# A change to a kernel

A Trainium2 kernel in raw Bass. Each change is traced through the code before it is run; then its result is given, and at the end why.

## The inputs

From the reference program:

~~~python
kernel_name = 'mk_macaron_d1_jaxref_r8_4f4652'
~~~

The reference program's inputs, by name, type and shape:

~~~text
L0_attn_x: float32 [4, 256, 256]
L0_attn_Wr: float32 [256, 256]
L0_attn_Wk: float32 [256, 256]
L0_attn_Wv: float32 [256, 256]
L0_attn_Wg: float32 [256, 256]
L0_attn_Wo: float32 [256, 256]
L0_attn_time_decay: float32 [16, 16]
L0_attn_time_first: float32 [16, 16]
L0_attn_tm_k: float32 [256]
L0_attn_tm_v: float32 [256]
L0_attn_tm_r: float32 [256]
L0_attn_tm_g: float32 [256]
L0_attn_ln_w: float32 [256]
L0_attn_ln_b: float32 [256]
L0_ffn_gate_weight: float32 [16, 256]
L0_ffn_e_score_correction_bias: float32 [16]
L0_ffn_gate_proj: float32 [16, 176, 256]
L0_ffn_up_proj: float32 [16, 176, 256]
L0_ffn_down_proj: float32 [16, 256, 176]
L0_ffn_shared_gate_w: float32 [352, 256]
L0_ffn_shared_up_w: float32 [352, 256]
L0_ffn_shared_down_w: float32 [256, 352]
~~~

## The kernel

This version passes the check below. Parts that the changes do not touch are left out, as marked.

~~~python
from contextlib import ExitStack
import concourse.bass as bass
import numpy as np
from concourse import mybir
F32 = mybir.dt.float32
F32R = mybir.dt.float32r
ALU = mybir.AluOpType
ACT = mybir.ActivationFunctionType
AX_X = mybir.AxisListType.X
P = 128
BATCH, SEQ, C = 4, 256, 256
TOKENS = BATCH * SEQ
HALVES = 2
N = TOKENS // HALVES
HB = BATCH // HALVES
K = C // P
HEADS, D = 16, 16
E, I, GROUPS, TOP_GROUPS, TOP_K, N_SHARED = 16, 176, 4, 2, 6, 2
ROUTE_SCALE = 2.5
EPS = 1e-5
SHARED_TILES = -(-I * N_SHARED // P)
EXPERT_TILES = E * I // P
TILES = SHARED_TILES + EXPERT_TILES
PASSES = 2 * HALVES
STEPS = PASSES * TILES
WCOLS = 2 * K * P + C
TT = N // P
UNITS = K * D
RAW, GR, DR = 3, 3, 5
BR, IR = 2, 3
CR = 3
# ... lines 32 to 38 stand in the diff
C_PAR = C_RSTG + TT * GROUPS
# ... lines 40 to 58 stand in the diff
    with ctx:
        def sb(name, shape, dt=F32):
            return ctx.enter_context(nc.sbuf_tensor(name, shape, dt))
        def pb(name, shape):
            return ctx.enter_context(nc.psum_tensor(name, shape, F32))
# ... lines 64 to 71 stand in the diff
        bias = cst[:, C_BIAS:C_BIAS + E]
        def par(name, k):
            at = C_PAR + K * PARAMS.index(name) + k
            return cst[:, at:at + 1]
        eps = sb("eps", [P, 1])
        lam = sb("lam", [P, K])
        decay = sb("decay", [P, K])
        decay_t = sb("decay_t", [P, K, N])
        early = sb("early", [P, (2 + PR) * N])
        assert (2 + PR) * N == 5 * K * C
        aw_raw = early[:].rearrange("p (m k c) -> p m k c", m=5, k=K)
        aw_hi = sb("aw_hi", [P, 5, K, C], F32R)
        aw_lo = sb("aw_lo", [P, 5, K, C], F32R)
# ... lines 85 to 110 left out
        ha = sb("ha", [P, K, N])
        hf = ha
        xx = sb("xx", [P, K, N])
        xm = sb("xm", [P, 2, K, N])
        xc, sq = xm[:, 0], xm[:, 1]
# ... lines 116 to 123 left out
        ysb = xm[:, 0]
        Y = pb("Y", [P, K, N])
# ... lines 126 to 128 left out
        A = [pb("A0", [P, N]), pb("A1", [P, N])]
        c_loaded, aw_loaded = sem("c_loaded"), sem("aw_loaded")
        cb_loaded = [sem(f"cb_loaded{i}") for i in range(CR)]
        comb_stored = sem("comb_stored")
# ... lines 133 to 145 stand in the diff
        g_done, u_done, down_done = sem("g_done"), sem("u_done"), sem("down_done")
        sil_done, up_done, scaled_done = sem("sil_done"), sem("up_done"), sem("scaled_done")
        in_hi_done, in_lo_done, ffn_added = sem("in_hi_done"), sem("in_lo_done"), sem("ffn_added")
        logits_done, tanh_done, route_step, comb_done, comb_tr, comb_t_done = (
            sem(n) for n in ("logits_done", "tanh_done", "route_step", "comb_done", "comb_tr", "comb_t_done"))
        xx_done, xm_done, xm_hi_done, xm_lo_done, proj_mm, proj_out = (
            sem(n) for n in ("xx_done", "xm_done", "xm_hi_done", "xm_lo_done", "proj_mm", "proj_out"))
        gate_sig, ruk_done, r_masked, diag_mm, diag_v = (
            sem(n) for n in ("gate_sig", "ruk_done", "r_masked", "diag_mm", "diag_v"))
        vb_loaded = [sem(f"vb_loaded{i}") for i in range(VR)]
        kv_done, scan_done, rs_done, red_done, o_added, o_gated = (
            sem(n) for n in ("kv_done", "scan_done", "rs_done", "red_done", "o_added", "o_gated"))
        og_hi_done, og_lo_done, wo_mm, y_out, z_step, att_added = (
            sem(n) for n in ("og_hi_done", "og_lo_done", "wo_mm", "y_out", "z_step", "att_added"))
        out_stored = sem("out_stored")
        block = ctx.enter_context(nc.Block())
        def half_x(half):
            return x[:, :, half * N:(half + 1) * N]
        cb_count = {x: ((x % TILES - SHARED_TILES + 1) * P - 1) // I - (x % TILES - SHARED_TILES) * P // I + 1
                    for x in range(STEPS) if x % TILES >= SHARED_TILES}
        def cb_value(s):
            slot = experts_before(s) % CR
            return 16 * sum(c for x, c in cb_count.items() if x <= s and experts_before(x) % CR == slot)
        def over_k(ap):
            return ap.unsqueeze(1).broadcast_to([P, K, N])
# ... lines 171 to 174 left out
        def slots_of(p, t):
            if p not in (1, 2) or not AT_UNITS <= t < AT_OUT:
                return ()
            first = (t - AT_UNITS) * SLOTS_PER_STEP
            return tuple(n for n in range(first, first + SLOTS_PER_STEP) if n < SLOTS)
        @block.sync
        def _(sp):
# ... lines 182 to 192 left out
            def pieces(s):
                first = (s % TILES - SHARED_TILES) * P
                at = first
                while at < first + P:
# ... lines 197 to 199 left out
                    at = end
            def load_cb(s):
# ... lines 202 to 214 left out
                if n >= CR:
                    sp.wait_ge(scaled_done, n - CR + 1)
                for e, lo, hi in pieces(s):
                    sp.dma_start(cb[lo:hi, n % CR, :], comb_d[e:e + 1, :].broadcast_to([hi - lo, N])).then_inc(
                        cb_loaded[n % CR], 16)
            for s in range(STEPS + V_AHEAD):
                load_cb(s - CB_AHEAD)
                vp, vt = divmod(s - V_AHEAD, TILES)
                if vp in (1, 2) and vt == AT_PREP:
                    sp.wait_ge(proj_out, K * (len(MIX) * (vp - 1) + 1))
                    for n in range(VR - 1):
                        load_vb(vp - 1, n)
                for n in slots_of(vp, vt):
                    load_vb(vp - 1, n + VR - 1)
                if s >= STEPS:
                    continue
                if s >= RAW:
                    sp.wait_ge(w_lo_done, s - RAW + 1)
                    sp.wait_ge(d_lo_done, s - RAW + 1)
                sp.dma_start(w_raw[:, s % RAW, :], w_d[s % TILES]).then_inc(w_loaded[s % RAW], 16)
                if s == 1:
                    sp.dma_start(half_x(1), x_d[:, :, N:TOKENS]).then_inc(x_loaded[1], 16)
                if s == 2:
                    sp.dma_start(aw_raw, aw_d).then_inc(aw_loaded, 16)
# ... lines 239 to 249 stand in the diff
            pool.wait_ge(dt_set, 1)
            starts = decay_t[:].rearrange("p k (b t) -> p (k b) t", t=SEQ)[:, :, 0:1]
            nc.gpsimd.memset(starts, 0.0).then_inc(dt_set, 1)
            def split_w(s):
# ... lines 254 to 257 left out
                nc.gpsimd.tensor_tensor(w_lo[:, s % GR, :], w_raw[:, s % RAW, 0:GU],
                                        w_hi[:, s % GR, :].bitcast(F32), ALU.subtract).then_inc(w_lo_done, 1)
            def scale(s):
# ... lines 261 to 263 left out
                nc.gpsimd.tensor_tensor(sil[:, s % BR, :], sil[:, s % BR, :], cb[:, n % CR, :],
                                        ALU.mult).then_inc(scaled_done, 1)
# ... lines 266 to 275 left out
            def slot(a, n):
                n -= READ_LAG
                i = UNITS * a + n
                if 0 <= n < UNITS:
                    pool.wait_ge(r_masked, a + 1)
                    pool.wait_ge(scan_done, i + 1)
                    if i >= PR:
                        pool.wait_ge(red_done, i - PR + 1)
                    nc.gpsimd.tensor_tensor(rs[:, i % PR, :], proj["r"][:, n // D, :], state[:, i % SR, 0:N],
                                            ALU.mult).then_inc(rs_done, 1)
            def og_low(a):
                pool.wait_ge(og_hi_done, a + 1)
                nc.gpsimd.tensor_tensor(og_lo, og, og_hi.bitcast(F32), ALU.subtract).then_inc(og_lo_done, 1)
            split_w(0)
            split_w(1)
            for s in range(STEPS):
                p, t = divmod(s, TILES)
                a, slots = p - 1, slots_of(p, t)
                if is_expert(s):
                    scale(s)
                for n in slots[:2]:
                    slot(a, n)
                if s + 2 < STEPS:
                    split_w(s + 2)
                for n in slots[2:]:
                    slot(a, n)
                if p in (1, 2):
                    if AT_MIX <= t < AT_MIX + 2:
                        for m in (2 * (t - AT_MIX), 2 * (t - AT_MIX) + 1):
                            mix_low(a, m)
                    if t == AT_OUT - 1:
                        og_low(a)
# ... lines 308 to 328 stand in the diff
                if p >= 2:
                    act.wait_ge(u_done, (p - 1) * TILES)
                nc.scalar.copy(h_hi[:, p % 2], hf[:]).then_inc(h_hi_done, 1)
            def route(p):
                act.wait_ge(logits_done, p + 1)
                if p:
                    act.wait_ge(comb_done, p)
                nc.scalar.activation(score[:], A[0][:, 0:TT * E].rearrange("p (t e) -> p t e", t=TT),
                                     ACT.Tanh, scale=0.5).then_inc(tanh_done, 1)
            def route_out(p):
                act.wait_ge(comb_tr, p + 1)
                if p:
                    act.wait_ge(comb_stored, 16 * p)
                nc.scalar.copy(comb_t[:], A[1][0:E, :]).then_inc(comb_t_done, 1)
            def w_high(s):
                act.wait_ge(w_loaded[s % RAW], 16 * (s // RAW + 1))
                if s >= GR:
                    act.wait_ge(u_done, s - GR + 1)
                nc.scalar.copy(w_hi[:, s % GR, :], w_raw[:, s % RAW, 0:GU]).then_inc(w_hi_done, 1)
# ... lines 348 to 354 stand in the diff
                if s >= BR:
                    act.wait_ge(up_done, s - BR + 1)
                nc.scalar.activation(sil[:, s % BR, :], G[:], ACT.Silu).then_inc(sil_done, 1)
# ... lines 358 to 364 stand in the diff
                act.wait_ge(xm_done, 2 * (i + 1))
                if i >= 2:
                    act.wait_ge(proj_mm, K * (i - 1))
# ... lines 368 to 370 left out
            def project_out(a, m):
                for k in range(K):
# ... lines 373 to 377 left out
                    nc.scalar.activation(proj[MIX[m]][:, k, :], A[k][:], func,
                                         scale=0.5 if MIX[m] == "g" else 1.0).then_inc(proj_out, 1)
            def og_high(a):
                act.wait_ge(o_gated, K * (a + 1))
                nc.scalar.copy(og_hi, og).then_inc(og_hi_done, 1)
            def y_copy(a):
# ... lines 384 to 422 stand in the diff
                                project_out(a, m - 2)
                            if t < AT_MIX + 2:
                                mix_high(a, m)
                    if t == AT_OUT - 1:
# ... lines 427 to 443 stand in the diff
            def step(ins):
                steps[0] += 1
# ... lines 446 to 462 stand in the diff
                nc.vector.reciprocal(rsd[:], sd[:]).then_inc(ln_rsd, 1)
                dve.wait_ge(ln_rsd, n + 1)
                if n:
                    dve.wait_ge(ln_h, n)
# ... lines 467 to 486 stand in the diff
                nc.vector.tensor_tensor(h_lo[:, p % 2], hf[:], h_hi[:, p % 2].bitcast(F32),
                                        ALU.subtract).then_inc(h_lo_done, 1)
            def top(values, thr, k, resets, out, t1, t2, cnt):
# ... lines 490 to 495 left out
                step(nc.vector.tensor_reduce(cnt, out, AX_X, ALU.add))
                step(nc.vector.tensor_tensor_scan(t2.rearrange(flat), resets, t1.rearrange(flat), 0.0,
                                                  ALU.mult, ALU.add))
                so_far()
                step(nc.vector.tensor_tensor(t2, t2, cnt.unsqueeze(2).broadcast_to([P, TT, n]), ALU.add))
# ... lines 501 to 507 left out
            def choose_groups(p):
                dve.wait_ge(tanh_done, p + 1)
                if p:
                    dve.wait_ge(comb_done, p)
                step(nc.vector.tensor_scalar(score[:], score[:], 0.5, 0.5, ALU.mult, ALU.add))
                so_far()
                step(nc.vector.tensor_tensor(choice[:], score[:], bias.unsqueeze(1).broadcast_to([P, TT, E]),
                                             ALU.add))
                so_far()
                by_two = choice[:].rearrange("p t (g a b) -> p (t g) a b", g=GROUPS, b=2)
                step(nc.vector.tensor_tensor(pair[:, 0], by_two[:, :, :, 0], by_two[:, :, :, 1], ALU.max))
                step(nc.vector.tensor_tensor(pair[:, 1], by_two[:, :, :, 0], by_two[:, :, :, 1], ALU.min))
                so_far()
                flat4 = [g4[:, i].rearrange("p t g -> p (t g)") for i in range(8)]
                step(nc.vector.tensor_tensor(flat4[0], pair[:, 0, :, 0], pair[:, 0, :, 1], ALU.max))
                step(nc.vector.tensor_tensor(flat4[1], pair[:, 0, :, 0], pair[:, 0, :, 1], ALU.min))
                step(nc.vector.tensor_tensor(flat4[2], pair[:, 1, :, 0], pair[:, 1, :, 1], ALU.max))
                so_far()
                step(nc.vector.tensor_tensor(flat4[7], flat4[1], flat4[2], ALU.max))
                so_far()
                step(nc.vector.tensor_tensor(flat4[3], flat4[0], flat4[7], ALU.add))
                so_far()
                gs = g4[:, 3]
                a, b, c, d = (gs[:, :, i] for i in range(GROUPS))
                hi1, lo1, hi2, lo2, thr, cnt, hi, lo = (g1[:, i] for i in range(8))
                step(nc.vector.tensor_tensor(hi1, a, b, ALU.max))
                step(nc.vector.tensor_tensor(lo1, a, b, ALU.min))
                step(nc.vector.tensor_tensor(hi2, c, d, ALU.max))
                step(nc.vector.tensor_tensor(lo2, c, d, ALU.min))
                so_far()
                step(nc.vector.tensor_tensor(lo, lo1, lo2, ALU.max))
                step(nc.vector.tensor_tensor(hi, hi1, hi2, ALU.min))
                so_far()
                step(nc.vector.tensor_tensor(thr, hi, lo, ALU.max))
                so_far()
            def choose_experts(p):
                gs = g4[:, 3]
                top(gs, g1[:, 4], TOP_GROUPS, cst[:, C_RSTG:C_RSTG + TT * GROUPS], g4[:, 4], g4[:, 5],
                    g4[:, 6], g1[:, 5])
                so_far()
                in_group = g4[:, 4].rearrange("p t g -> p (t g)").unsqueeze(2).broadcast_to(
                    [P, TT * GROUPS, E // GROUPS])
                step(nc.vector.tensor_tensor(rt[:, 0].rearrange(by_expert, g=GROUPS),
                                             choice[:].rearrange(by_expert, g=GROUPS), in_group, ALU.mult))
                so_far()
                for tt in range(TT):
                    step(nc.vector.max(out=top8[:, tt, :], in_=rt[:, 0, tt, :]))
                so_far()
            def weigh_experts(p):
# ... lines 557 to 559 left out
                total, scale = g1[:, 5], g1[:, 6]
# ... lines 561 to 568 left out
                step(nc.vector.tensor_tensor(rt[:, 3], rt[:, 4], scale.unsqueeze(2).broadcast_to([P, TT, E]),
                                             ALU.mult))
# ... lines 571 to 573 left out
                nc.vector.tensor_scalar(comb[:], rt[:, 3], ROUTE_SCALE, None, ALU.mult).then_inc(comb_done, 1)
            def tile(s):
# ... lines 576 to 581 left out
                    dve.wait_ge(in_lo_done, s - BR + 1)
                nc.vector.tensor_tensor(inter[:, s % BR, :], sil[:, s % BR, :], U[:], ALU.mult).then_inc(up_done, 1)
# ... lines 584 to 603 stand in the diff
                dve.wait_ge(ln_h, NORM[f"a{a}"] + 1)
                nc.vector.tensor_tensor(x4[:, :, 1:SEQ], h4[:, :, 0:SEQ - 1], h4[:, :, 1:SEQ],
                                        ALU.subtract).then_inc(xx_done, 1)
                nc.vector.tensor_tensor(x4[:, :, 0:1], h4[:, :, 1:2], h4[:, :, 0:1],
                                        ALU.subtract).then_inc(xx_done, 1)
            def mix(a, m):
# ... lines 610 to 617 left out
                for k in range(K):
                    nc.vector.scalar_tensor_tensor(
                        out=xm[:, m % 2, k, :], in0=xx[:, k, :], scalar=par(f"tm_{MIX[m]}", k),
                        in1=ha[:, k, :], op0=ALU.mult, op1=ALU.add).then_inc(xm_done, 1)
            def before_units(a):
                dve.wait_ge(proj_out, K * len(MIX) * (a + 1))
                nc.vector.tensor_scalar(proj["g"][:], proj["g"][:], 0.5, 0.5, ALU.mult,
                                        ALU.add).then_inc(gate_sig, 1)
# ... lines 626 to 637 left out
            def add_diag(a, k):
# ... lines 639 to 644 left out
                nc.vector.tensor_tensor(og[:, k, :], ysb[:, k, :], proj["g"][:, k, :],
                                        ALU.mult).then_inc(o_gated, 1)
            def scan(a, n):
# ... lines 648 to 651 left out
                nc.vector.tensor_tensor_scan(state[:, i % SR, 1:N + 1], decay_t[:, n // D, :], kv[:, i % 2, :],
                                             0.0, ALU.mult, ALU.add).then_inc(scan_done, 1)
            def outer(a, n):
# ... lines 655 to 658 left out
                nc.vector.tensor_tensor(kv[:, i % 2, :], proj["k"][:, n // D, :], vb[:, i % VR, :],
                                        ALU.mult).then_inc(kv_done, 1)
            def slot(a, n):
                if 0 <= n - SCAN_LAG < UNITS:
                    scan(a, n - SCAN_LAG)
                if n < UNITS:
                    outer(a, n)
# ... lines 666 to 672 stand in the diff
                                            ALU.mult, ALU.add).then_inc(z_step, 1)
                dve.wait_ge(z_step, K * (a + 1))
# ... lines 675 to 688 stand in the diff
            for s in range(STEPS):
                p, t = divmod(s, TILES)
                a, slots = p - 1, slots_of(p, t)
                for n in slots[:2]:
                    slot(a, n)
                if s:
                    tile_low(s - 1)
                if s + 2 < STEPS:
# ... lines 697 to 726 stand in the diff
                            mix(a, m)
                    if t == AT_PREP - 1:
                        dve.wait_ge(dt_done, K)
# ... lines 730 to 733 left out
                    if t == AT_PREP:
                        own_value(a)
# ... lines 736 to 751 stand in the diff
        def _(pe):
            def three(out, w_h, w_l, m_h, m_l, first, last):
# ... lines 754 to 768 stand in the diff
                    for k in range(K):
                        mm = nc.tensor.matmul(A[0][:, tt * E:(tt + 1) * E], hf[:, k, tt * P:(tt + 1) * P],
                                              gate_t[:, k, :], start=(k == 0), stop=(k == K - 1))
                mm.then_inc(logits_done, 1)
            def turn_comb(p):
                pe.wait_ge(ln_turned, NORM[f"f{p}"] + 1)
                pe.wait_ge(comb_done, p + 1)
                for tt in range(TT):
                    mm = nc.tensor.transpose(A[1][0:E, tt * P:(tt + 1) * P], comb[:, tt], ident)
                mm.then_inc(comb_tr, 1)
            def gate_up(s, gu):
                p = s // TILES
                bank, done, free = ((G, g_done, sil_done), (U, u_done, up_done))[gu]
                pe.wait_ge(w_lo_done, s + 1)
                if s % TILES == 0:
                    pe.wait_ge(h_hi_done, p + 1)
                    pe.wait_ge(h_lo_done, p + 1)
                if s:
                    pe.wait_ge(free, s)
                for k in range(K):
                    at = (gu * K + k) * P
                    mm = three(bank[:], w_hi[:, s % GR, at:at + P], w_lo[:, s % GR, at:at + P],
                               h_hi[:, p % 2, k, :], h_lo[:, p % 2, k, :], k == 0, k == K - 1)
                mm.then_inc(done, 1)
            def down(s):
                p, t = divmod(s, TILES)
                pe.wait_ge(d_lo_done, s + 1)
# ... lines 796 to 807 stand in the diff
                pe.wait_ge(xm_lo_done, i + 1)
                for c in range(K):
                    if m:
                        pe.wait_ge(proj_out, K * (i - 1) + c + 1)
                    for k in range(K):
                        cols = slice(c * P, (c + 1) * P)
                        mm = three(A[c][:], aw_hi[:, m, k, cols], aw_lo[:, m, k, cols],
                                   xm_hi[:, m % 2, k, :], xm_lo[:, m % 2, k, :], k == 0, k == K - 1)
                    mm.then_inc(proj_mm, 1)
            def diag(a):
                pe.wait_ge(ruk_done, K * (a + 1))
                for k in range(K):
                    pe.wait_ge(proj_out, K * len(MIX) * (a + 1))
                    nc.tensor.matmul(A[k][:], head_ones, xx[:, k, :], start=True, stop=True).then_inc(diag_mm, 1)
            def slot(a, n):
                n -= SUM_LAG
                if not 0 <= n < UNITS:
                    return
                i = UNITS * a + n
                k, j = divmod(n, D)
                pe.wait_ge(rs_done, i + 1)
                if j == 0 and K * a + k:
                    pe.wait_ge(o_added, K * a + k)
                nc.tensor.matmul(O[:], sum_j[:, j, :], rs[:, i % PR, :], start=(j == 0),
                                 stop=(j == D - 1)).then_inc(red_done, 1)
            def out_project(a):
# ... lines 834 to 836 left out
                for c in range(K):
                    for k in range(K):
                        cols = slice(c * P, (c + 1) * P)
# ... lines 840 to 884 stand in the diff
                            pe.wait_ge(aw_lo_done, 1)
                        for m in (2 * (t - AT_MIX) - 2, 2 * (t - AT_MIX) - 1):
                            project(a, m)
                    if t == AT_PREP:
                        pe.wait_ge(sum_loaded, 16)
# ... lines 890 to 911 stand in the diff
    sums = np.zeros((P, D, P), np.float32)
    for j in range(D):
# ... lines 914 to 917 left out
def kernel(**inputs):
# ... lines 919 to 922 left out
    pad = np.zeros((SHARED_TILES * P - I * N_SHARED, C), np.float32)
    def rows(shared, routed):
        return np.concatenate([shared, pad, routed.reshape(E * I, C)])
    gate = rows(a["ffn_shared_gate_w"], a["ffn_gate_proj"]).reshape(TILES, P, K, P).transpose(0, 3, 2, 1)
    up = rows(a["ffn_shared_up_w"], a["ffn_up_proj"]).reshape(TILES, P, K, P).transpose(0, 3, 2, 1)
    down = rows(a["ffn_shared_down_w"].T, a["ffn_down_proj"].transpose(0, 2, 1)).reshape(TILES, P, C)
# ... lines 929 to 947 left out
~~~

## The check

Each version is built for the chip and then run in the instruction-level simulator with its race detector on. The run must end, and the outputs must be finite and agree with the reference within bounds. A version can fail by a data race, a semaphore race, a deadlock, NaN or inf, wrong values, a read of memory that it has not written, or a refusal by the build. The simulator fills memory that was never written with NaN and refuses most reads of bytes that still belong to an earlier tile.

## Change 1, to the kernel above

~~~diff
--- before.py
+++ after.py
@@ -32,7 +32,7 @@
 PR, VR, SR = 3, 4, 3
 DOWN_LAG = 2
 GU = 2 * K * P
-C_ONES, C_HEAD, C_IDENT, C_GATE = 0, P, 2 * P, 3 * P
+C_HEAD, C_IDENT, C_GATE = 0, P, 2 * P
 C_BIAS = C_GATE + K * E
 C_RSTE = C_BIAS + E
 C_RSTG = C_RSTE + TT * E
@@ -40,19 +40,31 @@
 PARAMS = ("time_decay", "time_first", "tm_v", "tm_k", "tm_r", "tm_g", "ln_w", "ln_b")
 C_END = C_PAR + K * len(PARAMS)
 MIX = ("v", "k", "r", "g")
-AT_SPLIT, AT_NORM_B = 5, 8
-AT_NORM_A, AT_MIX, AT_PREP, AT_UNITS = 1, 3, 6, 7
+AT_SPLIT, AT_NORM_B, AT_DECAY = 5, 8, 14
+AT_NORM_A, AT_MIX, AT_PREP, AT_UNITS = 2, 3, 6, 7
 SLOTS_PER_STEP, SCAN_LAG, READ_LAG, SUM_LAG = 3, 1, 2, 4
 SLOTS = UNITS + SUM_LAG
 V_AHEAD, CB_AHEAD = 4, 3
 AT_OUT = AT_UNITS + -(-SLOTS // SLOTS_PER_STEP)
 AT_NORM_O, AT_NORM_F = AT_OUT + 1, AT_OUT + 3
 assert AT_NORM_F + 2 < TILES
-def route_part(s, part):
-    for p, first in ((0, -1), (1, AT_NORM_B + 2), (2, TILES + AT_NORM_F + 2), (3, 2 * TILES + AT_NORM_F + 2)):
-        if s == first + part:
-            return p
-    return None
+EARLY, MIDDLE, LATE = range(3)
+def norm_places():
+    places = {"f1": ((AT_NORM_B, MIDDLE), (AT_NORM_B + 1, EARLY))}
+    for a in range(HALVES):
+        at = TILES * (a + 1)
+        places[f"a{a}"] = ((at + AT_NORM_A, EARLY), (at + AT_NORM_A, LATE))
+        places[f"o{a}"] = ((at + AT_NORM_O, EARLY), (at + AT_NORM_O, LATE))
+        places[f"f{a + 2}"] = ((at + AT_NORM_F, MIDDLE), (at + AT_NORM_F + 1, EARLY))
+    return places
+PLACES = norm_places()
+ROUTE_AT = (0, AT_NORM_B + 2, TILES + AT_NORM_F + 2, 2 * TILES + AT_NORM_F + 2)
+def means_at(s, where):
+    return [n for n in PLACES if PLACES[n][0] == (s, where)]
+def variances_at(s, where):
+    return [n for n in PLACES if PLACES[n][1] == (s, where)]
+def routed_at(s):
+    return ROUTE_AT.index(s) if s in ROUTE_AT else None
 NORM = {"f0": 0, "f1": 1, "a0": 2, "o0": 3, "f2": 4, "a1": 5, "o1": 6, "f3": 7}
 def macaron(nc, x_d, w_d, aw_d, c_d, sums_d, comb_d, out_d):
     ctx = ExitStack()
@@ -64,8 +76,8 @@
         def sem(name):
             return ctx.enter_context(nc.semaphore(name))
         cst = sb("cst", [P, C_END])
+        ones_c = sb("ones_c", [P, P])
         sum_j = sb("sum_j", [P, D, P])
-        ones_c = cst[:, C_ONES:C_ONES + P]
         head_ones = cst[:, C_HEAD:C_HEAD + P]
         ident = cst[:, C_IDENT:C_IDENT + P]
         gate_t = cst[:, C_GATE:C_GATE + K * E].rearrange("p (k e) -> p k e", k=K)
@@ -133,13 +145,13 @@
         sum_loaded = sem("sum_loaded")
         x_loaded = [sem(f"x_loaded{half}") for half in range(HALVES)]
         w_loaded = [sem(f"w_loaded{i}") for i in range(RAW)]
-        eps_set, lam_done, decay_done, dt_set, dt_done = (
-            sem("eps_set"), sem("lam_done"), sem("decay_done"), sem("dt_set"), sem("dt_done"))
+        ones_set, eps_set, lam_done, decay_done, dt_set, dt_done = (
+            sem(n) for n in ("ones_set", "eps_set", "lam_done", "decay_done", "dt_set", "dt_done"))
         state0_set = sem("state0_set")
         aw_hi_done, aw_lo_done = sem("aw_hi_done"), sem("aw_lo_done")
-        ln_mean, ln_xc, ln_sq, ln_var, ln_turned, ln_sd, ln_rsd, ln_rstd, ln_h = (
-            sem(n) for n in ("ln_mean", "ln_xc", "ln_sq", "ln_var", "ln_turned", "ln_sd", "ln_rsd",
-                             "ln_rstd", "ln_h"))
+        ln_sum, ln_mean, ln_xc, ln_sq, ln_sqsum, ln_var, ln_turned, ln_sd, ln_rsd, ln_rstd, ln_h = (
+            sem(n) for n in ("ln_sum", "ln_mean", "ln_xc", "ln_sq", "ln_sqsum", "ln_var", "ln_turned",
+                             "ln_sd", "ln_rsd", "ln_rstd", "ln_h"))
         h_hi_done, h_lo_done = sem("h_hi_done"), sem("h_lo_done")
         w_hi_done, w_lo_done, d_hi_done, d_lo_done = (
             sem(n) for n in ("w_hi_done", "w_lo_done", "d_hi_done", "d_lo_done"))
@@ -239,11 +251,13 @@
                 if s == 3:
                     sp.dma_start(sum_j[:], sums_d).then_inc(sum_loaded, 16)
             for half in range(HALVES):
-                sp.wait_ge(ffn_added, HALVES + half + 1)
-                sp.dma_start(out_d[:, :, half * N:(half + 1) * N], half_x(half)).then_inc(out_stored, 16)
-            sp.wait_ge(out_stored, 16 * HALVES)
+                for k in range(K):
+                    sp.wait_ge(ffn_added, K * (HALVES + half) + k + 1)
+                    sp.dma_start(out_d[:, k, half * N:(half + 1) * N], half_x(half)[:, k, :]).then_inc(out_stored, 16)
+            sp.wait_ge(out_stored, 16 * K * HALVES)
         @block.gpsimd
         def _(pool):
+            nc.gpsimd.memset(ones_c[:], 1.0 / C).then_inc(ones_set, 1)
             nc.gpsimd.memset(eps[:], EPS).then_inc(eps_set, 1)
             nc.gpsimd.memset(state[:, :, 0:1], 0.0).then_inc(state0_set, 1)
             nc.gpsimd.memset(decay_t[:], 1.0).then_inc(dt_set, 1)
@@ -308,21 +322,21 @@
         @block.scalar
         def _(act):
             act.dma_start(cst[:], c_d).then_inc(c_loaded, 16)
-            act.wait_ge(c_loaded, 16)
-            td = cst[:, C_PAR:C_PAR + K]
-            nc.scalar.activation(lam[:], td, ACT.Exp).then_inc(lam_done, 1)
-            act.wait_ge(lam_done, 1)
-            nc.scalar.activation(decay[:], lam[:], ACT.Exp, scale=-1.0).then_inc(decay_done, 1)
-            act.wait_ge(eps_set, 1)
+            def set_decay():
+                act.wait_ge(c_loaded, 16)
+                nc.scalar.activation(lam[:], cst[:, C_PAR:C_PAR + K], ACT.Exp).then_inc(lam_done, 1)
+                act.wait_ge(lam_done, 1)
+                nc.scalar.activation(decay[:], lam[:], ACT.Exp, scale=-1.0).then_inc(decay_done, 1)
             def norm_squares(n):
-                act.wait_ge(ln_xc, n + 1)
-                if n:
-                    act.wait_ge(ln_var, n)
-                nc.scalar.activation(sq, xc, ACT.Square).then_inc(ln_sq, 1)
+                for k in range(K):
+                    act.wait_ge(ln_xc, K * n + k + 1)
+                    nc.scalar.activation(sq[:, k, :], xc[:, k, :], ACT.Square).then_inc(ln_sq, 1)
             def norm_root(n):
                 act.wait_ge(ln_turned, n + 1)
                 if n:
                     act.wait_ge(ln_rsd, n)
+                else:
+                    act.wait_ge(eps_set, 1)
                 nc.scalar.activation(sd[:], var_t[:, :, 0], ACT.Sqrt, bias=eps[:, 0:1]).then_inc(ln_sd, 1)
             def h_high(p):
                 act.wait_ge(ln_h, NORM[f"f{p}"] + 1)
@@ -348,7 +362,7 @@
             def down_high(s):
                 act.wait_ge(w_loaded[s % RAW], 16 * (s // RAW + 1))
                 if s >= DR:
-                    act.wait_ge(down_done, s - DR + 1)
+                    act.wait_ge(down_done, K * (s - DR + 1))
                 nc.scalar.copy(d_hi[:, s % DR, :], w_raw[:, s % RAW, GU:WCOLS]).then_inc(d_hi_done, 1)
             def tile(s):
                 act.wait_ge(g_done, s + 1)
@@ -358,7 +372,7 @@
             def tile_high(s):
                 act.wait_ge(up_done, s + 1)
                 if s >= IR:
-                    act.wait_ge(down_done, s - IR + 1)
+                    act.wait_ge(down_done, K * (s - IR + 1))
                 nc.scalar.copy(in_hi[:, s % IR, :], inter[:, s % BR, :]).then_inc(in_hi_done, 1)
             def mix_high(a, m):
                 i = len(MIX) * a + m
@@ -384,39 +398,44 @@
                 for k in range(K):
                     act.wait_ge(wo_mm, K * a + k + 1)
                     if a:
-                        act.wait_ge(ln_xc, NORM["o0"] + 1)
+                        act.wait_ge(ln_xc, K * (NORM["o0"] + 1))
                     nc.scalar.copy(ysb[:, k, :], A[k][:]).then_inc(y_out, 1)
             norm_squares(0)
-            norm_root(0)
-            h_high(0)
             for s in range(2):
                 w_high(s)
                 down_high(s)
+            norm_root(0)
+            h_high(0)
             route(0)
             for s in range(STEPS):
                 p, t = divmod(s, TILES)
-                a, slots = p - 1, slots_of(p, t)
+                a = p - 1
                 tile(s)
-                if (q := route_part(s, 3)) is not None:
-                    route_out(q)
+                for n in means_at(s, EARLY):
+                    norm_squares(NORM[n])
+                if s and (q := routed_at(s)) is not None:
+                    route(q)
                 if s + 2 < STEPS:
                     w_high(s + 2)
                     down_high(s + 2)
+                for n in variances_at(s, EARLY):
+                    norm_root(NORM[n])
+                if (q := routed_at(s - 2)) is not None:
+                    route_out(q)
                 tile_high(s)
+                for n in means_at(s, MIDDLE):
+                    norm_squares(NORM[n])
+                for n in variances_at(s, LATE):
+                    norm_root(NORM[n])
+                for n in variances_at(s, EARLY):
+                    h_high(int(n[1]))
                 if p == 0:
                     if t == AT_SPLIT:
                         act.wait_ge(aw_loaded, 16)
                         nc.scalar.copy(aw_hi[:], aw_raw).then_inc(aw_hi_done, 1)
-                    if t == AT_NORM_B:
-                        norm_squares(NORM["f1"])
-                    if t == AT_NORM_B + 1:
-                        norm_root(NORM["f1"])
-                        h_high(1)
+                    if t == AT_DECAY:
+                        set_decay()
                 if p in (1, 2):
-                    if t == AT_NORM_A:
-                        norm_squares(NORM[f"a{a}"])
-                    if t == AT_NORM_A + 1:
-                        norm_root(NORM[f"a{a}"])
                     if AT_MIX <= t <= AT_MIX + 2:
                         for m in (2 * (t - AT_MIX), 2 * (t - AT_MIX) + 1):
                             if t > AT_MIX:
@@ -427,17 +446,6 @@
                         og_high(a)
                     if t == AT_OUT:
                         y_copy(a)
-                    if t == AT_NORM_O:
-                        norm_squares(NORM[f"o{a}"])
-                    if t == AT_NORM_O + 1:
-                        norm_root(NORM[f"o{a}"])
-                    if t == AT_NORM_F:
-                        norm_squares(NORM[f"f{p + 1}"])
-                    if t == AT_NORM_F + 1:
-                        norm_root(NORM[f"f{p + 1}"])
-                        h_high(p + 1)
-                if s and (q := route_part(s, 0)) is not None:
-                    route(q)
         @block.vector
         def _(dve):
             steps = [0]
@@ -446,17 +454,44 @@
                 ins.then_inc(route_step, 1)
             def so_far():
                 dve.wait_ge(route_step, steps[0])
-            def norm_center(n, src):
+            def norm_source(name):
+                kind, i = name[0], int(name[1])
+                if kind == "o":
+                    dve.wait_ge(y_out, K * (i + 1))
+                    return ysb
+                if kind == "a":
+                    dve.wait_ge(ffn_added, K * (i + 1))
+                elif i < 2:
+                    dve.wait_ge(x_loaded[i], 16)
+                else:
+                    dve.wait_ge(att_added, K * (i - 1))
+                return half_x(i % HALVES)
+            def norm_sum(name):
+                n, src = NORM[name], norm_source(name)
+                if n:
+                    dve.wait_ge(ln_var, n)
+                nc.vector.tensor_tensor(sq[:, 0, :], src[:, 0, :], src[:, 1, :], ALU.add).then_inc(ln_sum, 1)
+            def norm_center(name):
+                n, src = NORM[name], norm_source(name)
                 dve.wait_ge(ln_mean, n + 1)
                 if n:
-                    dve.wait_ge(ln_sq, n)
+                    dve.wait_ge(ln_sq, K * n)
                     dve.wait_ge(ln_h, n)
-                nc.vector.tensor_tensor(xc, src, over_k(A[0][:]), ALU.subtract).then_inc(ln_xc, 1)
-            def norm_scale(n, dst):
+                for k in range(K):
+                    nc.vector.tensor_tensor(xc[:, k, :], src[:, k, :], A[0][:],
+                                            ALU.subtract).then_inc(ln_xc, 1)
+            def norm_square_sum(name):
+                n = NORM[name]
+                dve.wait_ge(ln_sq, K * (n + 1))
+                nc.vector.tensor_tensor(sq[:, 0, :], sq[:, 0, :], sq[:, 1, :], ALU.add).then_inc(ln_sqsum, 1)
+            def norm_turn(name):
+                n = NORM[name]
                 dve.wait_ge(ln_var, n + 1)
                 if n:
                     dve.wait_ge(ln_sd, n)
                 nc.vector.transpose(var_t[:].rearrange("p a b -> p (a b)"), A[1][:]).then_inc(ln_turned, 1)
+            def norm_scale(name, dst):
+                n = NORM[name]
                 dve.wait_ge(ln_sd, n + 1)
                 if n:
                     dve.wait_ge(ln_rstd, n)
@@ -467,20 +502,15 @@
                 nc.vector.transpose(rstd[:].rearrange("p (a b) -> p a b", b=32),
                                     rsd[:].unsqueeze(2).broadcast_to([P, N // 32, 32])).then_inc(ln_rstd, 1)
                 dve.wait_ge(ln_rstd, n + 1)
-                dve.wait_ge(ln_xc, n + 1)
+                dve.wait_ge(ln_xc, K * (n + 1))
                 nc.vector.tensor_tensor(dst, xc, over_k(rstd[:]), ALU.mult).then_inc(ln_h, 1)
-            def ffn_center(p):
-                if p < 2:
-                    dve.wait_ge(x_loaded[p], 16)
-                else:
-                    dve.wait_ge(att_added, K * (p - 1))
-                norm_center(NORM[f"f{p}"], half_x(p % HALVES))
             def ffn_scale(p):
                 if p:
                     dve.wait_ge(logits_done, p)
                     dve.wait_ge(h_hi_done, p)
                     dve.wait_ge(h_lo_done, p)
-                norm_scale(NORM[f"f{p}"], hf[:])
+                norm_scale(f"f{p}", hf[:])
+            def ffn_low(p):
                 dve.wait_ge(h_hi_done, p + 1)
                 if p >= 2:
                     dve.wait_ge(u_done, (p - 1) * TILES)
@@ -584,20 +614,21 @@
             def down_low(s):
                 dve.wait_ge(d_hi_done, s + 1)
                 if s >= DR:
-                    dve.wait_ge(down_done, s - DR + 1)
+                    dve.wait_ge(down_done, K * (s - DR + 1))
                 nc.vector.tensor_tensor(d_lo[:, s % DR, :], w_raw[:, s % RAW, GU:WCOLS],
                                         d_hi[:, s % DR, :].bitcast(F32), ALU.subtract).then_inc(d_lo_done, 1)
             def tile_low(s):
                 dve.wait_ge(in_hi_done, s + 1)
                 if s >= IR:
-                    dve.wait_ge(down_done, s - IR + 1)
+                    dve.wait_ge(down_done, K * (s - IR + 1))
                 nc.vector.tensor_tensor(in_lo[:, s % IR, :], inter[:, s % BR, :],
                                         in_hi[:, s % IR, :].bitcast(F32), ALU.subtract).then_inc(in_lo_done, 1)
             def add_ffn(p):
-                dve.wait_ge(down_done, (p + 1) * TILES)
-                xh = half_x(p % HALVES)
-                nc.vector.scalar_tensor_tensor(out=xh, in0=Y[:], scalar=0.5, in1=xh, op0=ALU.mult,
-                                               op1=ALU.add).then_inc(ffn_added, 1)
+                for k in range(K):
+                    dve.wait_ge(down_done, K * ((p + 1) * TILES - 1) + k + 1)
+                    xk = half_x(p % HALVES)[:, k, :]
+                    nc.vector.scalar_tensor_tensor(out=xk, in0=Y[:, k, :], scalar=0.5, in1=xk, op0=ALU.mult,
+                                                   op1=ALU.add).then_inc(ffn_added, 1)
             def shift(a):
                 h4 = ha[:].rearrange("p k (b t) -> p (k b) t", t=SEQ)
                 x4 = xx[:].rearrange("p k (b t) -> p (k b) t", t=SEQ)
@@ -666,7 +697,7 @@
                 if n == D - 1 + SUM_LAG:
                     add_diag(a, 0)
             def out_scale(a):
-                norm_scale(NORM[f"o{a}"], xx[:])
+                norm_scale(f"o{a}", xx[:])
                 dve.wait_ge(ln_h, NORM[f"o{a}"] + 1)
                 for k in range(K):
                     nc.vector.tensor_scalar(ha[:, k, :], xx[:, k, :], par("ln_w", k), par("ln_b", k),
@@ -675,14 +706,18 @@
                 for k in range(K):
                     xk = x[:, k, a * N:(a + 1) * N]
                     nc.vector.tensor_tensor(xk, xk, ha[:, k, :], ALU.add).then_inc(att_added, 1)
-            dve.wait_ge(c_loaded, 16)
-            dve.wait_ge(decay_done, 1)
-            dve.wait_ge(dt_set, 2)
-            for k in range(K):
-                nc.vector.tensor_scalar(decay_t[:, k, :], decay_t[:, k, :], decay[:, k:k + 1], None,
-                                        ALU.mult).then_inc(dt_done, 1)
-            ffn_center(0)
+            def spread_decay():
+                dve.wait_ge(decay_done, 1)
+                dve.wait_ge(dt_set, 2)
+                for k in range(K):
+                    nc.vector.tensor_scalar(decay_t[:, k, :], decay_t[:, k, :], decay[:, k:k + 1], None,
+                                            ALU.mult).then_inc(dt_done, 1)
+            norm_sum("f0")
+            norm_center("f0")
+            norm_square_sum("f0")
+            norm_turn("f0")
             ffn_scale(0)
+            ffn_low(0)
             down_low(0)
             down_low(1)
             choose_groups(0)
@@ -697,30 +732,46 @@
                     down_low(s + 2)
                 if t == DOWN_LAG - 1 and p:
                     add_ffn(p - 1)
+                    if p in (1, 2):
+                        norm_sum(f"a{a}")
+                for n in means_at(s, EARLY):
+                    if n[0] == "o":
+                        norm_sum(n)
+                    norm_center(n)
+                for n in variances_at(s, EARLY):
+                    norm_square_sum(n)
+                    norm_turn(n)
+                    ffn_scale(int(n[1]))
+                if s and (q := routed_at(s)) is not None:
+                    choose_groups(q)
+                if (q := routed_at(s - 1)) is not None:
+                    choose_experts(q)
                 tile(s)
                 for n in slots[2:]:
                     slot(a, n)
-                if (q := route_part(s, 1)) is not None:
-                    choose_experts(q)
-                if (q := route_part(s, 2)) is not None:
+                for n in variances_at(s, EARLY):
+                    ffn_low(int(n[1]))
+                for n in means_at(s, MIDDLE):
+                    norm_center(n)
+                for n in variances_at(s, LATE):
+                    norm_square_sum(n)
+                    norm_turn(n)
+                if (q := routed_at(s - 1)) is not None:
                     weigh_experts(q)
                 if p == 0:
+                    if t == AT_NORM_B - 1:
+                        norm_sum("f1")
                     if t == AT_SPLIT:
                         dve.wait_ge(aw_hi_done, 1)
                         nc.vector.tensor_tensor(aw_lo[:], aw_raw, aw_hi[:].bitcast(F32),
                                                 ALU.subtract).then_inc(aw_lo_done, 1)
-                    if t == AT_NORM_B:
-                        ffn_center(1)
-                    if t == AT_NORM_B + 1:
-                        ffn_scale(1)
+                    if t == AT_DECAY + 1:
+                        spread_decay()
                 if p in (1, 2):
                     if t == AT_NORM_A:
-                        dve.wait_ge(ffn_added, a + 1)
-                        norm_center(NORM[f"a{a}"], half_x(a))
-                    if t == AT_NORM_A + 1:
                         if a:
                             dve.wait_ge(att_added, K * a)
-                        norm_scale(NORM[f"a{a}"], ha[:])
+                        norm_scale(f"a{a}", ha[:])
                         shift(a)
                     if AT_MIX <= t < AT_MIX + 2:
                         for m in (2 * (t - AT_MIX), 2 * (t - AT_MIX) + 1):
@@ -736,16 +787,8 @@
                     if t == AT_OUT - 1:
                         add_diag(a, 1)
                     if t == AT_NORM_O:
-                        dve.wait_ge(y_out, K * (a + 1))
-                        norm_center(NORM[f"o{a}"], ysb)
-                    if t == AT_NORM_O + 1:
                         out_scale(a)
-                    if t == AT_NORM_F:
-                        ffn_center(p + 1)
-                    if t == AT_NORM_F + 1:
-                        ffn_scale(p + 1)
-                if (q := route_part(s, 0)) is not None:
-                    choose_groups(q)
+                        norm_sum(f"f{p + 1}")
             tile_low(STEPS - 1)
             add_ffn(PASSES - 1)
         @block.tensor
@@ -754,15 +797,18 @@
                 nc.tensor.matmul(out, w_h, m_h, start=first, stop=False)
                 nc.tensor.matmul(out, w_l, m_h, start=False, stop=False)
                 return nc.tensor.matmul(out, w_h, m_l, start=False, stop=last)
-            def norm_mean(n, src):
-                for k in range(K):
-                    mm = nc.tensor.matmul(A[0][:], ones_c, src[:, k, :], start=(k == 0), stop=(k == K - 1))
-                mm.then_inc(ln_mean, 1)
-            def norm_var(n):
-                pe.wait_ge(ln_sq, n + 1)
-                for k in range(K):
-                    mm = nc.tensor.matmul(A[1][:], ones_c, sq[:, k, :], start=(k == 0), stop=(k == K - 1))
-                mm.then_inc(ln_var, 1)
+            def norm_mean(name):
+                n = NORM[name]
+                pe.wait_ge(ln_sum, n + 1)
+                if n:
+                    pe.wait_ge(ln_xc, K * n)
+                nc.tensor.matmul(A[0][:], ones_c[:], sq[:, 0, :], start=True, stop=True).then_inc(ln_mean, 1)
+            def norm_var(name):
+                n = NORM[name]
+                pe.wait_ge(ln_sqsum, n + 1)
+                if n:
+                    pe.wait_ge(ln_turned, n)
+                nc.tensor.matmul(A[1][:], ones_c[:], sq[:, 0, :], start=True, stop=True).then_inc(ln_var, 1)
             def logits(p):
                 pe.wait_ge(ln_h, NORM[f"f{p}"] + 1)
                 for tt in range(TT):
@@ -796,12 +842,12 @@
                 pe.wait_ge(in_hi_done, s + 1)
                 pe.wait_ge(in_lo_done, s + 1)
                 if t == 0 and p:
-                    pe.wait_ge(ffn_added, p)
+                    pe.wait_ge(ffn_added, K * p)
                 for c in range(K):
                     cols = slice(c * P, (c + 1) * P)
                     mm = three(Y[:, c, :], d_hi[:, s % DR, cols], d_lo[:, s % DR, cols],
                                in_hi[:, s % IR, :], in_lo[:, s % IR, :], t == 0, t == TILES - 1)
-                mm.then_inc(down_done, 1)
+                    mm.then_inc(down_done, 1)
             def project(a, m):
                 i = len(MIX) * a + m
                 pe.wait_ge(xm_hi_done, i + 1)
@@ -840,45 +886,22 @@
                         mm = three(A[c][:], aw_hi[:, 4, k, cols], aw_lo[:, 4, k, cols],
                                    og_hi[:, k, :], og_lo[:, k, :], k == 0, k == K - 1)
                     mm.then_inc(wo_mm, 1)
-            pe.wait_ge(c_loaded, 16)
-            pe.wait_ge(x_loaded[0], 16)
-            norm_mean(0, half_x(0))
-            norm_var(0)
-            logits(0)
-            for s in range(STEPS + DOWN_LAG):
+            def others(s, where):
                 p, t = divmod(s, TILES)
-                a, slots = p - 1, slots_of(p, t)
-                if s < STEPS:
-                    gate_up(s, 0)
-                for n in slots[:1]:
-                    slot(a, n)
-                if s >= DOWN_LAG:
-                    down(s - DOWN_LAG)
-                if (q := route_part(s, 3)) is not None:
+                a = p - 1
+                for n in means_at(s, where):
+                    if n[0] != "o":
+                        pe.wait_ge(tanh_done, p + 1)
+                    norm_mean(n)
+                for n in variances_at(s, where):
+                    if n[0] != "o":
+                        pe.wait_ge(comb_t_done, p + 1)
+                    norm_var(n)
+                if where == EARLY and s and (q := routed_at(s)) is not None:
+                    logits(q)
+                if where == MIDDLE and (q := routed_at(s - 2)) is not None:
                     turn_comb(q)
-                if s >= STEPS:
-                    continue
-                for n in slots[1:2]:
-                    slot(a, n)
-                gate_up(s, 1)
-                for n in slots[2:]:
-                    slot(a, n)
-                if p == 0:
-                    if t == AT_NORM_B:
-                        pe.wait_ge(x_loaded[1], 16)
-                        pe.wait_ge(tanh_done, 1)
-                        norm_mean(NORM["f1"], half_x(1))
-                    if t == AT_NORM_B + 1:
-                        pe.wait_ge(comb_t_done, 1)
-                        norm_var(NORM["f1"])
-                if p in (1, 2):
-                    if t == AT_NORM_A:
-                        pe.wait_ge(ffn_added, a + 1)
-                        pe.wait_ge(tanh_done, p + 1)
-                        norm_mean(NORM[f"a{a}"], half_x(a))
-                    if t == AT_NORM_A + 1:
-                        pe.wait_ge(comb_t_done, p + 1)
-                        norm_var(NORM[f"a{a}"])
+                if where == LATE and p in (1, 2):
                     if AT_MIX < t <= AT_MIX + 2:
                         if t == AT_MIX + 1:
                             pe.wait_ge(ln_turned, NORM[f"a{a}"] + 1)
@@ -890,22 +913,32 @@
                         diag(a)
                     if t == AT_OUT:
                         out_project(a)
-                    if t == AT_NORM_O:
-                        pe.wait_ge(y_out, K * (a + 1))
-                        norm_mean(NORM[f"o{a}"], ysb)
-                    if t == AT_NORM_O + 1:
-                        norm_var(NORM[f"o{a}"])
-                    if t == AT_NORM_F:
-                        pe.wait_ge(att_added, K * (a + 1))
-                        norm_mean(NORM[f"f{p + 1}"], half_x((p + 1) % HALVES))
-                    if t == AT_NORM_F + 1:
-                        pe.wait_ge(ln_turned, NORM[f"o{a}"] + 1)
-                        norm_var(NORM[f"f{p + 1}"])
-                if s and (q := route_part(s, 0)) is not None:
-                    logits(q)
+            pe.wait_ge(ones_set, 1)
+            norm_mean("f0")
+            norm_var("f0")
+            pe.wait_ge(c_loaded, 16)
+            logits(0)
+            for s in range(STEPS + DOWN_LAG):
+                p, t = divmod(s, TILES)
+                a, slots = p - 1, slots_of(p, t)
+                if s < STEPS:
+                    gate_up(s, 0)
+                    others(s, EARLY)
+                for n in slots[:1]:
+                    slot(a, n)
+                if s >= DOWN_LAG:
+                    down(s - DOWN_LAG)
+                if s >= STEPS:
+                    continue
+                others(s, MIDDLE)
+                for n in slots[1:2]:
+                    slot(a, n)
+                gate_up(s, 1)
+                for n in slots[2:]:
+                    slot(a, n)
+                others(s, LATE)
 def constants():
     c = np.zeros((P, C_END), np.float32)
-    c[:, C_ONES:C_ONES + P] = 1.0 / C
     head = np.arange(P) // D
     c[:, C_HEAD:C_HEAD + P] = head[:, None] == head[None, :]
     c[:, C_IDENT:C_IDENT + P] = np.eye(P)
~~~

### Trace

1. The diff, hunk by hunk.
 - Constants: `C_ONES` goes, offsets shrink by P; `AT_NORM_A` 1 to 2; `AT_DECAY` 14; `PLACES`, `ROUTE_AT` and their lookups replace `route_part`.
 - Buffers: `ones_c` becomes its own SBUF tensor. New semaphores `ones_set`, `ln_sum`, `ln_sqsum`.
 - Sync: output stored per k, `ffn_added` counted K per half, `out_stored` to 64.
 - Pool: memset of `ones_c`.
 - Scalar: decay moves into `set_decay`; squares per k; `down_done` thresholds times K; loop order rewritten.
 - Vector: `norm_source`, `norm_sum`, `norm_center`, `norm_square_sum`, `norm_turn`, `ffn_low`; `add_ffn` per k; loop order rewritten.
 - Tensor: one matmul per mean (A[0]) and per variance (A[1]); `down_done` per c; `others(s, where)`.

2. Numbers. SHARED_TILES = 3, EXPERT_TILES = 22, TILES = 25, STEPS = 100. UNITS = 32, SLOTS = 36, AT_OUT = 7 + 12 = 19, AT_NORM_O = 20, AT_NORM_F = 22, and 24 < 25 holds. `ROUTE_AT` = (0, 10, 49, 74). PLACES: f1 (8 MIDDLE, 9 EARLY), a0 (27 EARLY, 27 LATE), o0 (45, 45), f2 (47 MIDDLE, 48 EARLY), a1 (52, 52), o1 (70, 70), f3 (72, 73).

3. Constants first. Who writes `ones_c` before PE reads it? Pool, `.then_inc(ones_set, 1)`; PE has `pe.wait_ge(ones_set, 1)` before `norm_mean("f0")`. The Vector engine lost `dve.wait_ge(c_loaded, 16)`. Its first `cst` read is in `choose_groups(0)`, after `tanh_done`, which follows `logits_done`, which follows PE's `c_loaded` wait. Closed by that chain. `eps` is closed by `act.wait_ge(eps_set, 1)` in the n = 0 branch.

4. Startup. DVE adds the two halves into `sq[:, 0]` (ln_sum 1), PE means (ln_mean 1), DVE centers (ln_xc 2), ACT squares (ln_sq 2), DVE adds in place (ln_sqsum 1), PE variance (ln_var 1). Does ACT overwrite `sq[:, 0]` while PE reads it? `norm_center` waits `ln_mean`, and ACT waits `ln_xc`, so no. ACT then does `w_high` and `down_high` for tiles 0 and 1, so d_hi_done = 2 before the loop. The later `norm_root(0)`, `h_high(0)` and `route(0)` meet DVE's `ffn_scale(0)`, `ffn_low(0)`, `down_low(0)`, `down_low(1)` in a consistent order.

5. `down_done` counts K per tile. Reuse of `d_hi` for tile s waits `K * (s - DR + 1)`, which is the full count through tile s-5. `add_ffn(0)` at k = 0 waits 2*24 + 1 = 49, the c = 0 matmuls of tile 24; k = 1 waits 50. Can DVE's read of Y[:, 0] meet PE's write of Y[:, 1] in one bank? N = 512 fp32 is 2 KiB, one bank each, so the k slices are in separate banks. The next pass's first `down` waits `ffn_added >= K * p`. Closed.

6. Norm f1. At s = 7 DVE makes the sum at the end of the iteration. At s = 8 MIDDLE, DVE centers after `tile(8)`, and ACT squares after `down_high(10)` and `tile_high(8)`. DVE's `down_low(10)` has its partner already issued. At s = 9 ACT does `norm_root` after `down_high(11)`; DVE does `norm_square_sum` after `down_low(11)`. `h_high(1)` comes after `tile_high(9)`, which needs DVE `tile(9)`, and DVE puts `ffn_low(1)` after `tile(9)`. No cycle.

7. Route 1 at s = 10. ACT's `route(1)` stands before `down_high(12)`. It waits `logits_done` 2 and `comb_done` 1. PE issues `logits(1)` in EARLY of s = 10, on `ln_h` 2 from s = 9; `comb_done` 1 comes from DVE at s = 1. Neither needs DVE of s = 10, so DVE waiting in `down_low(12)` is released. Closed.

8. Norm a0, s = 27, is the first mean placed EARLY. The sum is made at s = 26: `add_ffn(0)` then `norm_sum("a0")`, with ln_var already 2. PE at s = 27 issues `gate_up(27, 0)`, then `norm_mean("a0")`, with `tanh_done >= 2` (met at s = 10), and ln_mean becomes 3.

 Does ACT's place fit DVE's? ACT at s = 27:
 `tile(s)`; `for n in means_at(s, EARLY): norm_squares(NORM[n])`; only afterwards `w_high(s + 2)`, `down_high(s + 2)`.
 `norm_squares(2)` waits `ln_xc >= 2*2 + 0 + 1 = 5`. So far ln_xc is 4, from f0 and f1.

 DVE at s = 27: `tile_low(26)`; `down_low(s + 2)`; then `for n in means_at(s, EARLY): ... norm_center(n)`.
 `down_low(29)` starts with `dve.wait_ge(d_hi_done, s + 1)`, which is 30. Tiles 0 and 1 give 2, and ACT iterations 0 to 26 give 27 more, total 29. The 30th comes from `down_high(29)`, in ACT iteration 27, behind `norm_squares(2)`.

9. The cycle: ACT waits for ln_xc 5, incremented only by DVE's `norm_center("a0")`. DVE is held at d_hi_done 30, incremented only by ACT's `down_high(29)`. Could another line supply either? `ln_xc` is incremented only in `norm_center`, `d_hi_done` only in `down_high`. Could a queue reorder past the wait? The Trainium skill's page "TensorE: Matmul & The Clock Gate" states that ACT and DVE are strict FIFO. It also says that TensorE alone reorders, and then only weight loads. So neither engine can pass its wait.

10. Does anything stop earlier? `tile(27)` on ACT needs g_done 28, and PE `gate_up(27, 0)` needs sil_done 27 and w_lo_done 28. Pool's `split_w(27)` ran in its iteration 25, so it is available. The engines do arrive at these waits.

11. Remaining places. o0 (s = 45) and a1 (s = 52) have the same EARLY order and would meet the same cycle. A[0] and A[1] reuse from one norm to the next closes: `norm_mean` waits `ln_xc` K*n, `norm_var` waits `ln_turned` n. `set_decay` at t = 14 precedes `spread_decay` at t = 15. The store waits 5 to 8 of `ffn_added` match K per pass.

12. Weighing. The steps before s = 27 show no unordered access in the printed lines. The wait cycle at s = 27 depends only on program order and is met on every schedule. The forecast is that the run stops with ACT waiting on `ln_xc` and DVE on `d_hi_done`, and the other engines drain behind them.

Verdict before the run: it deadlocks (chance of passing: 3 in 100).

### Result

The version deadlocked.

~~~text
DeadlockException: Deadlock detected!
simulate(): machine quiescent with 7 timeline(s) still parked — deadlock:
  Core 0: DVE waits for ACT, ACT waits for DVE.
  Core 0: DVE is stuck at I-3525 (EventSemaphore, just before kernel.py:618): d_hi_done (Sem136) is 29 and must be >= 30. ACT I-2068 (TensorCopy, kernel.py:366) would add 1, but comes 5 instructions after I-2060, where ACT is stuck; 70 more instructions would add to it.
  Core 0: ACT is stuck at I-2060 (Activation, kernel.py:333): ln_xc (Sem123) is 4 and must be >= 5. DVE I-3531 (TensorTensor, kernel.py:481) would add 1, but comes 4 instructions after I-3525, where DVE is stuck; 11 more instructions would add to it.
  Core 0: PE is stuck at I-5776 (EventSemaphore, just before kernel.py:811): ln_sqsum (Sem125) is 2 and must be >= 3. DVE I-3538 (TensorTensor, kernel.py:486) would add 1, but comes 8 instructions after I-3525, where DVE is stuck; 5 more instructions would add to it.
  Core 0: PL is stuck at I-927 (EventSemaphore, just before kernel.py:272): w_hi_done (Sem134) is 29 and must be >= 30. ACT I-2065 (TensorCopy, kernel.py:361) would add 1, but comes 3 instructions after I-2060, where ACT is stuck; 70 more instructions would add to it.
  Core 0: SP is stuck at I-217 (EventSemaphore, just before kernel.py:246): w_lo_done (Sem135) is 29 and must be >= 30. PL I-928 (TensorTensor, kernel.py:272) would add 1, but comes 1 instruction after I-927, where PL is stuck; 70 more instructions would add to it.
~~~

## Trying a fix

Steps 8 and 9 found it: DVE's `d_hi_done` 29 of 30 and ACT's `ln_xc` 4 of 5 hold each other. ACT's early squares must follow `down_high(s + 2)`, as DVE's `norm_center` follows `down_low(s + 2)`; one move covers s = 27, 45, 52 and 70.

~~~diff
--- before.py
+++ after.py
@@ -412,6 +412,4 @@
                 a = p - 1
                 tile(s)
-                for n in means_at(s, EARLY):
-                    norm_squares(NORM[n])
                 if s and (q := routed_at(s)) is not None:
                     route(q)
@@ -419,4 +417,6 @@
                     w_high(s + 2)
                     down_high(s + 2)
+                for n in means_at(s, EARLY):
+                    norm_squares(NORM[n])
                 for n in variances_at(s, EARLY):
                     norm_root(NORM[n])
~~~

At s = 27 `down_high(29)` now needs only `down_done` 50, which PE gives at s = 26. DVE then passes `down_low(29)` and centers, and ACT squares before `tile_high(27)`; DVE's `tile(27)` does not wait for those squares. The late variance follows on all three engines. No wait or count changes. The remaining risk is a fault after s = 27 that the deadlock hid, above all in left-out lines; the printed chains appear ordered. Chance of passing: 88 in 100.

The patched version passed the check.

The passing run confirms that the cycle is gone and that norms o0, a1 and o1 complete; the patched version was not run on a chip. The patch cures the fault and adds no wait. It gives up the early squares' place ahead of the weight copies, yet they stay ahead of `tile_high(s)`. One word is false: `down_high(29)` does not need "only" `down_done` 50, since `act.wait_ge(w_loaded[s % RAW], 16 * (s // RAW + 1))` asks 160 too. That DVE's `tile(27)` does not wait for those squares rests on left-out lines of `tile`; the cure does not depend on it, since ACT's squares wait only for DVE's `norm_center`, which stands ahead of `tile(27)`.

## Why change 1 failed

The deciding rule comes from the code's program order and the Trainium skill's statement that ACT and DVE queues are strict FIFO: neither engine can issue past its own unmet wait.

In the kernel before the change, ACT ran `down_high(s + 2)` and `tile_high(s)` before any loop norm, so `down_low` always had its partner.

A chip would be harmed too: there, as here, each semaphore's next increment stands behind the other engine's wait, so the run would hang, by the skill's account an unsatisfiable wait (not run).

The trace in hindsight. The forecast was right. Step 8 decided it by comparing the two engines' program order; its counts match the message. Step 9 closed the cycle and step 10 showed that both engines arrive. The result confirms that steps 4, 6 and 7 hold as far as progress to s = 27. It leaves step 11's later places untested in the failing version; the patched version passed with these same norms, which fits the step's account of reuse but does not test its claim that o0 and a1 would meet the same cycle. Step 11's list omits o1 (s = 70), which has the same order.

To carry over. When work is moved on an in-order engine, list the order of that engine's increments and waits beside those of the engines it exchanges them with, and check that each increment stands ahead of any wait whose supplier waits, directly or through further engines, on that increment.
